# Complete transformer layer (layernorm, differential attention, routed two-expert FFN) in hand-synchronised code for all engines

A Trainium2 kernel in raw Bass, reviewed for correctness before it was run.

## The reference

~~~python
import numpy as np
import jax
import jax.numpy as jnp
def _softmax(x, axis=-1):
    return jax.nn.softmax(x, axis=axis)
def _gelu(x):
    return jax.nn.gelu(x, approximate=True)
def _silu(x):
    return jax.nn.silu(x)
def _sigmoid(x):
    return jax.nn.sigmoid(x)
def _layernorm(x, axis=-1, eps=1e-05):
    m = jnp.mean(x, axis=axis, keepdims=True)
    v = jnp.var(x, axis=axis, keepdims=True)
    return (x - m) / jnp.sqrt(v + eps)
def _scatter_add(tgt, idx, src, axis=0):
    return tgt.at[idx].add(src)
def _segment_sum(src, seg, n):
    return jax.ops.segment_sum(src, seg, n)
kernel_name = 'mk_prb_d1_jaxref_r8_79e585'
def setup_inputs(seed: int=0):
    np.random.seed(seed)
    _w = jnp.asarray
    def _L0_attn_setup():
        import jax, jax.numpy as jnp
        import numpy as np
        B, S, E, H, D = (1, 256, 128, 16, 64)
        LAM_INIT = 0.8
        LN_EPS = 1e-05
        key = jax.random.key(seed)
        ks = jax.random.split(key, 6)
        w = 0.02
        return {'X': jax.random.normal(ks[0], (B, S, E), dtype=jnp.float32), 'Wq': jax.random.normal(ks[1], (H, E, 2 * D), dtype=jnp.float32) * w, 'bq': jnp.zeros((H, 2 * D), dtype=jnp.float32), 'Wk': jax.random.normal(ks[2], (H, E, 2 * D), dtype=jnp.float32) * w, 'bk': jnp.zeros((H, 2 * D), dtype=jnp.float32), 'Wv': jax.random.normal(ks[3], (H, E, D), dtype=jnp.float32) * w, 'bv': jnp.zeros((H, D), dtype=jnp.float32), 'Wo': jax.random.normal(ks[4], (H * D, E), dtype=jnp.float32) * w, 'bo': jnp.zeros((E,), dtype=jnp.float32), 'gamma': jnp.ones((E,), dtype=jnp.float32), 'beta': jnp.zeros((E,), dtype=jnp.float32), 'lam': jnp.float32(0.5)}
    _L0_attn_in = _L0_attn_setup()
    def _L0_ffn_setup():
        import jax, jax.numpy as jnp
        import numpy as np
        from jax import lax
        B, N, D, H, E, K = (16, 128, 128, 512, 8, 2)
        key = jax.random.key(seed)
        ks = jax.random.split(key, 12)
        s = 0.02
        return {'x': jax.random.normal(ks[0], (B, N, D), jnp.float32), 'alpha': jnp.asarray(0.9, jnp.float32), 'w_gate': jax.random.normal(ks[1], (D, E), jnp.float32) * s, 'b_gate': jnp.zeros((E,), jnp.float32), 'W1m': jax.random.normal(ks[2], (D, H), jnp.float32) * s, 'b1m': jnp.zeros((H,), jnp.float32), 'W2m': jax.random.normal(ks[3], (H, D), jnp.float32) * s, 'b2m': jnp.zeros((D,), jnp.float32), 'W1e': jax.random.normal(ks[4], (E, D, H), jnp.float32) * s, 'b1e': jnp.zeros((E, H), jnp.float32), 'W2e': jax.random.normal(ks[5], (E, H, D), jnp.float32) * s, 'b2e': jnp.zeros((E, D), jnp.float32)}
    _L0_ffn_in = _L0_ffn_setup()
    _d = {'L0_attn_X': _L0_attn_in['X'], 'L0_attn_Wq': _L0_attn_in['Wq'], 'L0_attn_bq': _L0_attn_in['bq'], 'L0_attn_Wk': _L0_attn_in['Wk'], 'L0_attn_bk': _L0_attn_in['bk'], 'L0_attn_Wv': _L0_attn_in['Wv'], 'L0_attn_bv': _L0_attn_in['bv'], 'L0_attn_Wo': _L0_attn_in['Wo'], 'L0_attn_bo': _L0_attn_in['bo'], 'L0_attn_gamma': _L0_attn_in['gamma'], 'L0_attn_beta': _L0_attn_in['beta'], 'L0_attn_lam': _L0_attn_in['lam'], 'L0_ffn_alpha': _L0_ffn_in['alpha'], 'L0_ffn_w_gate': _L0_ffn_in['w_gate'], 'L0_ffn_b_gate': _L0_ffn_in['b_gate'], 'L0_ffn_W1m': _L0_ffn_in['W1m'], 'L0_ffn_b1m': _L0_ffn_in['b1m'], 'L0_ffn_W2m': _L0_ffn_in['W2m'], 'L0_ffn_b2m': _L0_ffn_in['b2m'], 'L0_ffn_W1e': _L0_ffn_in['W1e'], 'L0_ffn_b1e': _L0_ffn_in['b1e'], 'L0_ffn_W2e': _L0_ffn_in['W2e'], 'L0_ffn_b2e': _L0_ffn_in['b2e']}
    _x0 = _d['L0_attn_X']
    _d['L0_attn_X'] = jax.random.normal(jax.random.fold_in(jax.random.key(seed), 1), (2, 1024, 128), dtype=_x0.dtype)
    del _x0
    return _d
def reference(L0_attn_X, L0_attn_Wq, L0_attn_bq, L0_attn_Wk, L0_attn_bk, L0_attn_Wv, L0_attn_bv, L0_attn_Wo, L0_attn_bo, L0_attn_gamma, L0_attn_beta, L0_attn_lam, L0_ffn_alpha, L0_ffn_w_gate, L0_ffn_b_gate, L0_ffn_W1m, L0_ffn_b1m, L0_ffn_W2m, L0_ffn_b2m, L0_ffn_W1e, L0_ffn_b1e, L0_ffn_W2e, L0_ffn_b2e):
    def _L0_attn_ref(X, Wq, bq, Wk, bk, Wv, bv, Wo, bo, gamma, beta, lam):
        import jax, jax.numpy as jnp
        import numpy as np
        B, S, E, H, D = (1, 256, 128, 16, 64)
        LAM_INIT = 0.8
        LN_EPS = 1e-05
        Q = jnp.einsum('bse,hec->bhsc', X, Wq) + bq[None, :, None, :]
        K = jnp.einsum('bse,hec->bhsc', X, Wk) + bk[None, :, None, :]
        V = jnp.einsum('bse,hed->bhsd', X, Wv) + bv[None, :, None, :]
        d = Wv.shape[-1]
        Q1, Q2 = (Q[..., :d], Q[..., d:])
        K1, K2 = (K[..., :d], K[..., d:])
        s = 1.0 / jnp.sqrt(jnp.float32(d))
        A1 = jnp.einsum('bhqd,bhkd->bhqk', Q1, K1) * s
        A2 = jnp.einsum('bhqd,bhkd->bhqk', Q2, K2) * s
        P = jax.nn.softmax(A1, axis=-1) - lam * jax.nn.softmax(A2, axis=-1)
        O = jnp.einsum('bhqk,bhkd->bhqd', P, V)
        Ocat = jnp.transpose(O, (0, 2, 1, 3)).reshape(O.shape[0], O.shape[2], -1)
        Y = Ocat @ Wo + bo
        mu = jnp.mean(Y, axis=-1, keepdims=True)
        var = jnp.var(Y, axis=-1, keepdims=True)
        Yn = (Y - mu) * jax.lax.rsqrt(var + LN_EPS) * gamma + beta
        return Yn * (1.0 - LAM_INIT)
    def _L0_ffn_ref(x, alpha, w_gate, b_gate, W1m, b1m, W2m, b2m, W1e, b1e, W2e, b2e):
        import jax, jax.numpy as jnp
        import numpy as np
        from jax import lax
        B, N, D, H, E, K = (16, 128, 128, 512, 8, 2)
        main = jax.nn.gelu(x @ W1m + b1m) @ W2m + b2m
        logits = jnp.mean(x, axis=1) @ w_gate + b_gate
        probs = jax.nn.softmax(logits, axis=-1)
        top_vals, top_idx = lax.top_k(probs, K)
        gate_w = top_vals / jnp.sum(top_vals, axis=-1, keepdims=True)
        W1g = W1e[top_idx]
        b1g = b1e[top_idx]
        W2g = W2e[top_idx]
        b2g = b2e[top_idx]
        h = jax.nn.gelu(jnp.einsum('bnd,bkdh->bknh', x, W1g) + b1g[:, :, None, :])
        eo = jnp.einsum('bknh,bkhd->bknd', h, W2g) + b2g[:, :, None, :]
        expert_out = jnp.einsum('bk,bknd->bnd', gate_w, eo)
        a = jnp.clip(alpha, 0.1, 1.0)
        return a * main + (1.0 - a) * expert_out
    x = L0_attn_X
    xn = _layernorm(x, axis=-1)
    x = x + _L0_attn_ref(xn, L0_attn_Wq, L0_attn_bq, L0_attn_Wk, L0_attn_bk, L0_attn_Wv, L0_attn_bv, L0_attn_Wo, L0_attn_bo, L0_attn_gamma, L0_attn_beta, L0_attn_lam) + _L0_ffn_ref(xn, L0_ffn_alpha, L0_ffn_w_gate, L0_ffn_b_gate, L0_ffn_W1m, L0_ffn_b1m, L0_ffn_W2m, L0_ffn_b2m, L0_ffn_W1e, L0_ffn_b1e, L0_ffn_W2e, L0_ffn_b2e)
    return x
_drawn_inputs = setup_inputs
def setup_inputs(seed=0):
    import zlib
    import numpy as np
    out = dict(_drawn_inputs(seed))
    spreads = {'L0_attn_bq': (0.0, 0.8),
     'L0_attn_bk': (0.0, 2.0),
     'L0_attn_bv': (0.0, 0.74),
     'L0_attn_bo': (0.0, 0.282),
     'L0_attn_gamma': (1.0, 0.2),
     'L0_attn_beta': (0.0, 0.471),
     'L0_ffn_b_gate': (0.0, 0.763),
     'L0_ffn_b1m': (0.0, 0.404),
     'L0_ffn_b2m': (0.0, 0.1),
     'L0_ffn_b1e': (0.0, 0.8),
     'L0_ffn_b2e': (0.0, 0.8)}
    factors = {'L0_attn_Wq': 8.0,
     'L0_attn_Wk': 8.0,
     'L0_attn_Wv': 8.0,
     'L0_ffn_w_gate': 8.0,
     'L0_ffn_W1e': 8.0,
     'L0_ffn_W2e': 8.0}
    for name, (base, spread) in spreads.items():
        noise = np.random.default_rng([zlib.crc32(name.encode()), seed]).standard_normal(out[name].shape)
        drawn = base * np.exp(spread * noise) if base else spread * noise
        out[name] = jnp.asarray(drawn.astype(out[name].dtype))
    for name, factor in factors.items():
        out[name] = (out[name] * factor).astype(out[name].dtype)
    return out
~~~

## The kernel

A first version; none has passed the check yet.

The kernel computes the whole layer in one launch: pre-layernorm, 16-head differential attention over two batches of 1024 tokens, and a dense FFN mixed with two gated experts per batch, all added to the residual. Projections and scores use float32r matmuls on high/low splits, so they keep near-fp32 accuracy. Q, K and V are staged in DRAM scratch, and attention runs as a software pipeline of 256 query-tile steps with a peeled first trip, a dynamic loop, a peeled last trip and a drain. Expert weights are fetched by routed index and scaled while attention runs, and the output layernorm overlaps the FFN units.

~~~python
from contextlib import ExitStack
import concourse.bass as bass
from concourse import mybir
F32 = mybir.dt.float32
F32R = mybir.dt.float32r
U32 = mybir.dt.uint32
ALU = mybir.AluOpType
ACT = mybir.ActivationFunctionType
AX = mybir.AxisListType
P = 128
B, S, E = 2, 1024, 128
H, D = 16, 64
TOK = B * S
NT = TOK // P
TB = S // P
IT = B * H
STEPS = IT * TB
QB = 4
KC = S // P
HID, NEXP, TOPK = 512, 8, 2
HC = HID // P
SETS = 1 + B * TOPK
BANK = 512
UNITS = B * (1 + TOPK) * HC
SET_STEPS = 4 + 2 * SETS + 4 * B
BODY = 2 * TB
LN_EPS = 1e-5
OUT_SCALE = 0.2
QK_SCALE = 0.125
GELU_A, GELU_C = 0.044715, 0.7978845608028654
def build(nc, X, Wq, bq, Wk, bk, Wv, bv, Wo, bo, gamma, beta, lam,
          alpha, w_gate, b_gate, W1m, b1m, W2m, b2m, W1e, b1e, W2e, b2e, out):
    q_scratch = nc.dram_tensor("q_scratch", (IT, P, S), F32, kind="Internal").ap()
    k_scratch = nc.dram_tensor("k_scratch", (IT, P, S), F32, kind="Internal").ap()
    v_scratch = nc.dram_tensor("v_scratch", (IT, P, KC * D), F32, kind="Internal").ap()
    gate_scratch = nc.dram_tensor("gate_scratch", (1, B * TOPK), F32, kind="Internal").ap()
    with ExitStack() as ctx:
        def sb(name, cols, dt=F32):
            return ctx.enter_context(nc.sbuf_tensor(name, [P, cols], dt))
        def sem(name):
            return ctx.enter_context(nc.semaphore(name))
        x_all = sb("x_all", NT * E)
        x3 = x_all[:, :].rearrange("p (t e) -> p t e", e=E)
        xT_hi = sb("xT_hi", TOK, F32R)
        xT_lo = sb("xT_lo", TOK, F32R)
        y_acc = sb("y_acc", NT * E)
        y3 = y_acc[:, :].rearrange("p (t e) -> p t e", e=E)
        wo_dup = sb("wo_dup", H * E)
        wo3 = wo_dup[:, :].rearrange("p (h e) -> p h e", e=E)
        work = sb("work", 8192)
        pt = sb("pt", 8192)
        q_st = sb("q_st", 2 * 2 * S, F32R)
        k_hi = sb("k_hi", 2 * 2 * S, F32R)
        k_lo = sb("k_lo", 2 * 2 * S, F32R)
        v_h = sb("v_h", 2 * KC * D)
        p_mix = sb("p_mix", 2 * S)
        o_t = sb("o_t", 2 * BANK)
        ident = sb("ident", P)
        bv_bc = sb("bv_bc", H * D)
        wqk_raw = sb("wqk_raw", 2 * 2 * P)
        wqk_hi = sb("wqk_hi", 2 * 2 * P, F32R)
        wqk_lo = sb("wqk_lo", 2 * 2 * P, F32R)
        w1_raw = sb("w1_raw", SETS * HID)
        w2 = sb("w2", SETS * HC * E)
        bq_col = sb("bq_col", H)
        bk_col = sb("bk_col", H)
        b1_col = sb("b1_col", SETS * HC)
        b2_bc = sb("b2_bc", SETS * E)
        gb_bc = sb("gb_bc", 3 * E)
        small = sb("small", 512)
        top_idx = sb("top_idx", 8, U32)
        sum_x, mean_x, var_x = (small[:, i * NT:(i + 1) * NT] for i in range(3))
        std_x, rstd_x, tmp_x = (small[:, i * NT:(i + 1) * NT] for i in range(3, 6))
        rowsum = small[:, 96:100]
        mean_tok = small[:, 100:102]
        lam_neg = small[:, 102:103]
        a_mix = small[:, 103:104]
        a_rest = small[:, 104:105]
        coef = small[:, 105:105 + SETS]
        coef_half = small[:, 110:110 + SETS]
        gates = small[:, 116:120]
        logit, prob = small[0:B, 120:128], small[0:B, 128:136]
        lg_max, lg_sum = small[0:B, 136:137], small[0:B, 137:138]
        top8 = small[0:B, 138:146]
        gate_w = small[0:B, 146:148]
        bg_bc = small[0:B, 148:156]
        neg_max = small[:, 160:164]
        l_sum = small[:, 164:172]
        mix_c = small[:, 172:174]
        l_inv = small[:, 176:176 + 32]
        wg = small[:, 208:216]
        lam_in = small[:, 216:217]
        al_in = small[:, 217:218]
        bq_s = small[:, 224:240]
        raw_q, raw_k = work[:, 0:2 * S], work[:, 2 * S:4 * S]
        e_buf = work[:, 4 * S:8 * S].rearrange("p (n s t) -> p n s t", n=2, s=2)
        pt4 = pt[:, :].rearrange("p (n c q) -> p n c q", n=2, c=KC)
        qs4 = q_st[:, :].rearrange("p (n s t) -> p n s t", n=2, s=2)
        kh4 = k_hi[:, :].rearrange("p (n s t) -> p n s t", n=2, s=2)
        kl4 = k_lo[:, :].rearrange("p (n s t) -> p n s t", n=2, s=2)
        vh4 = v_h[:, :].rearrange("p (n c d) -> p n c d", n=2, c=KC)
        wv_raw = w1_raw[:, 0:H * D]
        wv_hi, wv_lo = k_hi[:, 0:H * D], k_lo[:, 0:H * D]
        v_st = [t[:, :].rearrange("p (h c d) -> p h c d", h=H, c=KC) for t in (pt, work)]
        qk_out = pt[:, :].rearrange("p (n w t) -> p n w t", n=2, w=2)
        w1_hi, w1_lo = q_st[:, 0:SETS * HID], k_hi[:, 0:SETS * HID]
        hidden = [pt[:, i * S:(i + 1) * S] for i in range(4)]
        z_buf = [work[:, i * S:(i + 1) * S] for i in range(2)]
        t_buf = [work[:, (2 + i) * S:(3 + i) * S] for i in range(2)]
        y_sq = p_mix[:, :].rearrange("p (t e) -> p t e", e=E)
        w1r3 = w1_raw[:, :].rearrange("p (s n) -> p s n", s=SETS)
        w24 = w2[:, :].rearrange("p (s c e) -> p s c e", s=SETS, c=HC)
        ps = ctx.enter_context(nc.psum_tensor("ps", [P, 8 * BANK], F32))
        slot = [ps[:, i * S:(i + 1) * S] for i in range(3)]
        pt_ps = ps[:, 6 * BANK:7 * BANK]
        o_ps = ps[:, 7 * BANK:8 * BANK]
        x_loaded = [sem(f"x_loaded{b}") for b in range(B)]
        small_loaded, bias_loaded = sem("small_loaded"), sem("bias_loaded")
        wv_loaded, wo_loaded, experts_loaded = sem("wv_loaded"), sem("wo_loaded"), sem("experts_loaded")
        id_ready, ln_step, sqrt_done = sem("id_ready"), sem("ln_step"), sem("sqrt_done")
        xn_ready, xt_ps, xt_hi, xt_lo = sem("xn_ready"), sem("xt_ps"), sem("xt_hi"), sem("xt_lo")
        wv_split, v_mm, v_evac = sem("wv_split"), sem("v_mm"), sem("v_evac")
        v_stored = [sem(f"v_stored{b}") for b in range(B)]
        route, route_mm, route_act = sem("route"), sem("route_mm"), sem("route_act")
        gates_out, gates_in, set_step = sem("gates_out"), sem("gates_in"), sem("set_step")
        bqs_ready = sem("bqs_ready")
        w_loaded = [sem(f"w_loaded{i}") for i in range(2)]
        w_split, q_mm, k_mm, q_evac, k_evac = (sem("w_split"), sem("q_mm"), sem("k_mm"), sem("q_evac"),
                                               sem("k_evac"))
        qk_stored = [sem(f"qk_stored{i}") for i in range(2)]
        raw_loaded = sem("raw_loaded")
        v_loaded = [sem(f"v_loaded{i}") for i in range(2)]
        khi_done, qhi_done, split_done = sem("khi_done"), sem("qhi_done"), sem("split_done")
        s_ready, max_done, exp_done = sem("s_ready"), sem("max_done"), sem("exp_done")
        recip_done, c_done, mix_done = sem("recip_done"), sem("c_done"), sem("mix_done")
        pt_ready, pt_evac = sem("pt_ready"), sem("pt_evac")
        pv_done, o_evac, y_mm, y_evac = sem("pv_done"), sem("o_evac"), sem("y_mm"), sem("y_evac")
        w1_split, h_mm, z_done, g_step = sem("w1_split"), sem("h_mm"), sem("z_done"), sem("g_step")
        tanh_done, h_done, out_mm, f_out = sem("tanh_done"), sem("h_done"), sem("out_mm"), sem("f_out")
        lny, lny_pool, lny_sqrt, res_ready = sem("lny"), sem("lny_pool"), sem("lny_sqrt"), sem("res_ready")
        stored = sem("stored")
        def after(eng, s, count):
            if not isinstance(count, int) or count > 0:
                eng.wait_ge(s, count)
        def now(g, k, lag=0):
            return not isinstance(g, int) or 0 <= g * BODY + k - lag < STEPS
        def attention(eng, step, lag):
            for k in range(BODY):
                step(0, k)
            with eng.Fori(1, STEPS // BODY - 1) as g:
                for k in range(BODY):
                    step(g, k)
            for k in range(BODY):
                step(STEPS // BODY - 1, k)
            for k in range(lag):
                step(STEPS // BODY, k)
        SLOT = [k % 3 for k in range(2 * BODY)]
        def last_user(k):
            return next(d for d in range(1, 2 * BODY + 1) if SLOT[(k - d) % (2 * BODY)] == SLOT[k])
        block = ctx.enter_context(nc.Block())
        @block.sync
        def _(sp):
            xv = X.rearrange("b (t p) e -> p (b t) e", p=P)
            for b in range(B):
                sp.dma_start(x3[:, b * TB:(b + 1) * TB, :], xv[:, b * TB:(b + 1) * TB, :]).then_inc(x_loaded[b], 16)
            sp.dma_start(wv_raw.rearrange("p (h d) -> p h d", h=H), Wv.rearrange("h e d -> e h d"))\
                .then_inc(wv_loaded, 16)
            sp.dma_start(bv_bc[:, :], bv.rearrange("h d -> (h d)").partition_broadcast(P)).then_inc(bias_loaded, 16)
            for i, v in enumerate((gamma, beta, bo)):
                sp.dma_start(gb_bc[:, i * E:(i + 1) * E], v.partition_broadcast(P)).then_inc(bias_loaded, 16)
            for half in range(2):
                sp.dma_start(wo3[half * D:(half + 1) * D, :, :], Wo.rearrange("(h d) e -> d h e", d=D))\
                    .then_inc(wo_loaded, 16)
            for b in range(B):
                sp.wait_ge(v_evac, 2 * TB * (b + 1))
                sp.dma_start(v_scratch[b * H:(b + 1) * H, :, :].rearrange("h p n -> p h n"),
                             (pt, work)[b][:, :].rearrange("p (h n) -> p h n", h=H)).then_inc(v_stored[b], 16)
            def store_qk(g, par):
                h = 2 * g + par
                sp.wait_ge(q_evac, 2 * h + 2)
                sp.dma_start(q_scratch.rearrange("(b h) p t -> h p b t", b=B)[bass.ds(h, 1), :, :, :]
                             .rearrange("o p b t -> (o p) b t"),
                             qk_out[:, par, 0, :].rearrange("p (b t) -> p b t", b=B)).then_inc(qk_stored[par], 16)
                sp.wait_ge(k_evac, 2 * h + 2)
                sp.dma_start(k_scratch.rearrange("(b h) p t -> h p b t", b=B)[bass.ds(h, 1), :, :, :]
                             .rearrange("o p b t -> (o p) b t"),
                             qk_out[:, par, 1, :].rearrange("p (b t) -> p b t", b=B)).then_inc(qk_stored[par], 16)
            with sp.Fori(0, H // 2) as g:
                for par in range(2):
                    store_qk(g, par)
            for par in range(2):
                sp.wait_ge(qk_stored[par], 32 * (H // 2))
            for b in range(B):
                sp.wait_ge(v_stored[b], 16)
            def load(i, par):
                after(sp, split_done, 2 * i)
                for half in range(2):
                    rows = slice(half * D, (half + 1) * D)
                    for dst, src in ((raw_q, q_scratch), (raw_k, k_scratch)):
                        sp.dma_start(dst[rows, :].rearrange("p (s t) -> p s t", s=2),
                                     src[bass.ds(i, 1), :, :].rearrange("o (s d) t -> (o d) s t", d=D))\
                            .then_inc(raw_loaded, 16)
                after(sp, pv_done, 2 * i - 2)
                sp.dma_start(v_h[:, par * KC * D:(par + 1) * KC * D],
                             v_scratch[bass.ds(i, 1), :, :].rearrange("o p n -> (o p) n"))\
                    .then_inc(v_loaded[par], 16)
            load(0, 0)
            load(1, 1)
            with sp.Fori(1, IT // 2) as g:
                for par in range(2):
                    load(2 * g + par, par)
            ov = out.rearrange("b (t p) e -> p (b t) e", p=P)
            for i in range(NT // 4):
                sp.wait_ge(f_out, i + 1)
                sp.dma_start(ov[:, 4 * i:4 * i + 4, :], y3[:, 4 * i:4 * i + 4, :]).then_inc(stored, 16)
            sp.wait_ge(stored, 16 * NT // 4)
        @block.gpsimd
        def _(pool):
            pool.memset(ident[:, :], 0.0).then_inc(id_ready, 1)
            pool.wait_ge(id_ready, 1)
            pool.affine_select(out=ident[:, :], in_=ident[:, :], compare_op=ALU.not_equal, fill=1.0,
                               base=0, pattern=[[-1, P]], channel_multiplier=1).then_inc(id_ready, 1)
            pool.dma_start(wg, w_gate).then_inc(small_loaded, 16)
            pool.dma_start(bg_bc, b_gate.partition_broadcast(B)).then_inc(small_loaded, 16)
            pool.dma_start(lam_in, lam.partition_broadcast(P)).then_inc(small_loaded, 16)
            pool.dma_start(al_in, alpha.partition_broadcast(P)).then_inc(small_loaded, 16)
            pool.wait_ge(wv_loaded, 16)
            pool.tensor_copy(wv_hi, wv_raw).then_inc(wv_split, 1)
            pool.wait_ge(wv_split, 1)
            pool.tensor_tensor(wv_lo, wv_raw, wv_hi.bitcast(F32), ALU.subtract).then_inc(wv_split, 1)
            def split_w(g, par, first):
                h = 2 * g + par
                sl = slice(par * 2 * P, (par + 1) * 2 * P)
                pool.wait_ge(w_loaded[par], 32 * g + 32)
                if not first:
                    pool.wait_ge(k_mm, 2 * h - 2)
                pool.tensor_copy(wqk_hi[:, sl], wqk_raw[:, sl]).then_inc(w_split, 1)
                pool.wait_ge(w_split, 2 * h + 1)
                pool.tensor_tensor(wqk_lo[:, sl], wqk_raw[:, sl], wqk_hi[:, sl].bitcast(F32), ALU.subtract)\
                    .then_inc(w_split, 1)
            for par in range(2):
                split_w(0, par, True)
            with pool.Fori(1, H // 2) as g:
                for par in range(2):
                    split_w(g, par, False)
            def load_set(s_, w1, b1, w2_, b2):
                pool.dma_start(w1r3[:, s_, :], w1).then_inc(experts_loaded, 16)
                pool.dma_start(w24[:, s_, :, :], w2_.rearrange("(c p) e -> p c e", p=P)).then_inc(experts_loaded, 16)
                pool.dma_start(b1_col[:, s_ * HC:(s_ + 1) * HC], b1).then_inc(experts_loaded, 16)
                pool.dma_start(b2_bc[:, s_ * E:(s_ + 1) * E], b2.partition_broadcast(P)).then_inc(experts_loaded, 16)
            pool.wait_ge(wv_split, 2)
            load_set(0, W1m, b1m, W2m, b2m)
            pool.wait_ge(route, 15)
            pool.dma_start(gate_scratch.rearrange("o (b k) -> (o b) k", b=B), gate_w).then_inc(gates_out, 16)
            for b in range(B):
                for c in range(TOPK):
                    e = pool.value_load(top_idx[b:b + 1, c:c + 1], min_val=0, max_val=NEXP - 1)
                    load_set(1 + TOPK * b + c, W1e[bass.ds(e, 1), :, :].rearrange("o a n -> (o a) n"),
                             b1e[bass.ds(e, 1), :, :].rearrange("o p c -> (o p) c"),
                             W2e[bass.ds(e, 1), :, :].rearrange("o n e -> (o n) e"),
                             b2e[bass.ds(e, 1), :].rearrange("o n -> (o n)"))
            pool.wait_ge(gates_out, 16)
            pool.dma_start(gates, gate_scratch.rearrange("o n -> (o n)").partition_broadcast(P))\
                .then_inc(gates_in, 16)
            def split_lo(i, par):
                pool.wait_ge(khi_done, i + 1)
                pool.tensor_tensor(k_lo[:, par * 2 * S:(par + 1) * 2 * S], raw_k,
                                   k_hi[:, par * 2 * S:(par + 1) * 2 * S].bitcast(F32), ALU.subtract)\
                    .then_inc(split_done, 1)
                pool.wait_ge(qhi_done, i + 1)
                low = q_st[D:P, par * 2 * S:(par + 1) * 2 * S]
                pool.tensor_tensor(low, raw_q[D:P, :], low.bitcast(F32), ALU.subtract).then_inc(split_done, 1)
            split_lo(0, 0)
            split_lo(1, 1)
            pool.wait_ge(gates_in, 16)
            pool.tensor_scalar(coef[:, 1:SETS], gates, a_rest, None, ALU.mult).then_inc(set_step, 1)
            pool.tensor_copy(coef[:, 0:1], a_mix).then_inc(set_step, 1)
            pool.wait_ge(set_step, 2)
            pool.tensor_scalar(coef_half, coef, 0.5, None, ALU.mult).then_inc(set_step, 1)
            pool.tensor_scalar(gb_bc[:, 0:2 * E], gb_bc[:, 0:2 * E], OUT_SCALE, None, ALU.mult).then_inc(set_step, 1)
            pool.wait_ge(experts_loaded, 64 * SETS)
            bias = b2_bc[:, :].rearrange("p (s e) -> p s e", s=SETS)
            done = 4
            for s_ in range(SETS):
                pool.tensor_scalar(bias[:, s_, :], bias[:, s_, :], coef[:, s_:s_ + 1], None, ALU.mult)\
                    .then_inc(set_step, 1)
                done += 1
            pool.wait_ge(set_step, done)
            for b in range(B):
                first = bias[:, 1 + TOPK * b, :]
                for v in (bias[:, 2 + TOPK * b, :], bias[:, 0, :], gb_bc[:, E:2 * E]):
                    pool.tensor_tensor(first, first, v, ALU.add).then_inc(set_step, 1)
                    done += 1
                    pool.wait_ge(set_step, done)
                xb = x3[:, b * TB:(b + 1) * TB, :]
                pool.tensor_tensor(xb, xb, first.unsqueeze(1).to_broadcast([P, TB, E]), ALU.add)\
                    .then_inc(set_step, 1)
                done += 1
            for s_ in range(SETS):
                part = w2[:, s_ * HC * E:(s_ + 1) * HC * E]
                pool.tensor_scalar(part, part, coef_half[:, s_:s_ + 1], None, ALU.mult).then_inc(set_step, 1)
                done += 1
            assert done == SET_STEPS
            with pool.Fori(1, IT // 2) as g:
                for par in range(2):
                    split_lo(2 * g + par, par)
            def bc_tok(v):
                return v.unsqueeze(2).to_broadcast([P, NT, E])
            pool.wait_ge(lny, 2)
            pool.tensor_tensor(y3, y3, bc_tok(mean_x), ALU.subtract).then_inc(lny_pool, 1)
            pool.wait_ge(lny_pool, 1)
            pool.tensor_tensor(y_sq, y3, y3, ALU.mult).then_inc(lny_pool, 1)
            pool.wait_ge(lny, 8)
            pool.tensor_tensor(y3, y3, bc_tok(rstd_x), ALU.mult).then_inc(lny_pool, 1)
            pool.wait_ge(lny_pool, 3)
            pool.tensor_tensor(y3, y3, gb_bc[:, 0:E].unsqueeze(1).to_broadcast([P, NT, E]), ALU.mult)\
                .then_inc(lny_pool, 1)
            pool.wait_ge(lny_pool, 4)
            pool.tensor_tensor(y3, y3, x3, ALU.add).then_inc(res_ready, 1)
        @block.tensor
        def _(pe):
            pe.wait_ge(id_ready, 2)
            for i in range(NT):
                if i % 8 == 0:
                    pe.wait_ge(xn_ready, i // 8 + 1)
                mm = pe.transpose(ps[:, i * P:(i + 1) * P], p_mix[:, i * E:(i + 1) * E], ident[:, :])
                if i % 4 == 3:
                    mm.then_inc(xt_ps, 1)
            pe.wait_ge(wv_split, 2)
            for i in range(NT):
                for hv in range(2):
                    u = 2 * i + hv
                    bank = 4 + u % 4
                    if u % 8 == 0:
                        pe.wait_ge(xt_lo, i // 4 + 1)
                    after(pe, v_evac, u - 3)
                    for j, (a, w) in enumerate(((xT_hi, wv_hi), (xT_lo, wv_hi), (xT_hi, wv_lo))):
                        mm = pe.matmul(ps[:, bank * BANK:(bank + 1) * BANK], a[:, i * P:(i + 1) * P],
                                       w[:, hv * BANK:(hv + 1) * BANK], start=j == 0, stop=j == 2)
                    mm.then_inc(v_mm, 1)
            pe.wait_ge(route, 2)
            pe.wait_ge(small_loaded, 64)
            pe.matmul(ps[0:B, 0:NEXP], mean_tok, wg, start=True, stop=True).then_inc(route_mm, 1)
            pe.wait_ge(v_evac, 2 * NT)
            pe.wait_ge(route, 3)
            def project(g, par, first):
                h = 2 * g + par
                pe.wait_ge(w_split, 2 * h + 2)
                for w, evac, mm_sem in ((0, q_evac, q_mm), (1, k_evac, k_mm)):
                    for half in range(2):
                        if not first:
                            pe.wait_ge(evac, 2 * h - 1 + half)
                        for j, (wt, a) in enumerate(((wqk_hi, xT_hi), (wqk_lo, xT_hi), (wqk_hi, xT_lo))):
                            c0 = (par * 2 + w) * P
                            for q in range(2):
                                col = half * S + q * BANK
                                mm = pe.matmul(ps[:, w * 2 * S + col:w * 2 * S + col + BANK],
                                               wt[:, c0:c0 + P], a[:, col:col + BANK], start=j == 0, stop=j == 2)
                        mm.then_inc(mm_sem, 1)
            project(0, 0, True)
            project(0, 1, False)
            with pe.Fori(1, H // 2) as g:
                for par in range(2):
                    project(g, par, False)
            pe.wait_ge(q_evac, 2 * H)
            pe.wait_ge(k_evac, 2 * H)
            def scores(g, k, s):
                tile = 2 * k + s
                n = g * BODY + k
                after(pe, exp_done, 2 * n + s + 1 - last_user(tile))
                par, q0 = k // TB, (k % TB) * P
                for j, kk in enumerate((kh4, kl4)):
                    for half in range(2):
                        cols = slice(half * BANK, (half + 1) * BANK)
                        mm = pe.matmul(slot[SLOT[tile]][:, cols], qs4[:, par, s, q0:q0 + P], kk[:, par, s, cols],
                                       start=j == 0, stop=j == 1)
                mm.then_inc(s_ready, 1)
            def turn(g, k, half):
                n = g * BODY + k - 2
                if half == 0:
                    pe.wait_ge(mix_done, n + 1)
                after(pe, pt_evac, 2 * n + half)
                for c in range(4):
                    col = (k % 2) * S + (half * 4 + c) * P
                    mm = pe.transpose(pt_ps[:, c * P:(c + 1) * P], p_mix[:, col:col + P], ident[:, :])
                mm.then_inc(pt_ready, 1)
            def pv(g, kb, c0):
                blk = g * (BODY // QB) + kb - 1
                if c0 == 0:
                    pe.wait_ge(pt_evac, 2 * QB * (blk + 1))
                    after(pe, y_evac, blk)
                    if kb % 2 == 1:
                        pe.wait_ge(v_loaded[kb // 2], 16 * (g + 1))
                for c in (c0, c0 + 1):
                    half = c % 2
                    mm = pe.matmul(o_ps[half * D:(half + 1) * D, :], vh4[:, ((kb - 1) // 2) % 2, c, :],
                                   pt4[:, (kb - 1) % 2, c, :], start=c < 2, stop=c >= KC - 2,
                                   skip_group_check=True)
                if c0 == KC - 2:
                    mm.then_inc(pv_done, 1)
            def out_proj(g, kb):
                head = (g * 2 + kb // 2 - 1) % H
                pe.wait_ge(o_evac, g * (BODY // QB) + kb - 1)
                for t in range(QB):
                    col = (kb % 2) * BANK + t * P
                    mm = pe.matmul(o_ps[:, t * E:(t + 1) * E], o_t[:, col:col + P],
                                   wo_dup[:, bass.ds(head * E, E)], start=True, stop=True, skip_group_check=True)
                mm.then_inc(y_mm, 1)
            def step(g, k):
                kb, j = divmod(k, QB)
                if now(g, k):
                    if k % TB == 0:
                        pe.wait_ge(split_done, 2 * (g * 2 + k // TB) + 2)
                    scores(g, k, 0)
                if now(g, k, 2):
                    turn(g, k, 0)
                if j == 0 and now(g, k, 2 * QB):
                    out_proj(g, kb)
                if j in (2, 3) and now(g, k - j, QB):
                    pv(g, kb, 4 * (j - 2))
                if now(g, k):
                    scores(g, k, 1)
                if now(g, k, 2):
                    turn(g, k, 1)
                if j in (2, 3) and now(g, k - j, QB):
                    pv(g, kb, 4 * (j - 2) + 2)
            pe.wait_ge(wo_loaded, 32)
            attention(pe, step, QB + 1)
            pe.wait_ge(w1_split, 2)
            def hidden_mm(u):
                b, i = divmod(u, (1 + TOPK) * HC)
                f, c = divmod(i, HC)
                col = (0 if f == 0 else TOPK * b + f) * HID + c * P
                after(pe, z_done, u - 1)
                for j, (w, a) in enumerate(((w1_hi, xT_hi), (w1_lo, xT_hi), (w1_hi, xT_lo))):
                    for half in range(2):
                        t0 = b * S + half * BANK
                        mm = pe.matmul(slot[u % 2][:, half * BANK:(half + 1) * BANK], w[:, col:col + P],
                                       a[:, t0:t0 + BANK], start=j == 0, stop=j == 2)
                mm.then_inc(h_mm, 1)
            def output_mm(u):
                b, i = divmod(u, (1 + TOPK) * HC)
                f, c = divmod(i, HC)
                pe.wait_ge(h_done, u + 1)
                for t in range(TB):
                    out_ps = ps[:, (4 + 2 * b) * BANK + t * E:(4 + 2 * b) * BANK + (t + 1) * E]
                    mm = pe.matmul(out_ps, hidden[u % 4][:, t * P:(t + 1) * P],
                                   w24[:, 0 if f == 0 else TOPK * b + f, c, :],
                                   start=i == 0 and t % 4 == 0, stop=i == (1 + TOPK) * HC - 1,
                                   skip_group_check=True)
                mm.then_inc(out_mm, 1)
            pe.wait_ge(y_evac, STEPS // QB)
            for u in range(UNITS + 2):
                if u < UNITS:
                    hidden_mm(u)
                if u >= 2:
                    if u == 2:
                        pe.wait_ge(set_step, SET_STEPS)
                    output_mm(u - 2)
        @block.scalar
        def _(act):
            act.dma_start(bq_col[:, :], bq).then_inc(bias_loaded, 16)
            act.dma_start(bk_col[:, :], bk).then_inc(bias_loaded, 16)
            def load_w(g, par):
                h = 2 * g + par
                for w, src in enumerate((Wq, Wk)):
                    c0 = (par * 2 + w) * P
                    act.dma_start(wqk_raw[:, c0:c0 + P],
                                  src[bass.ds(h, 1), :, :].rearrange("o e c -> (o e) c")).then_inc(w_loaded[par], 16)
            load_w(0, 0)
            load_w(0, 1)
            for b in range(B):
                act.wait_ge(ln_step, 10 * b + 6)
                act.activation(std_x[:, b * TB:(b + 1) * TB], var_x[:, b * TB:(b + 1) * TB], ACT.Sqrt)\
                    .then_inc(sqrt_done, 1)
            for i in range(NT // 4):
                act.wait_ge(xt_ps, i + 1)
                act.activation(xT_hi[:, i * BANK:(i + 1) * BANK], ps[:, i * BANK:(i + 1) * BANK], ACT.Copy,
                               accum_out=rowsum[:, i:i + 1]).then_inc(xt_hi, 1)
            act.wait_ge(bias_loaded, 96)
            act.mul(bq_s, bq_col[:, :], QK_SCALE).then_inc(bqs_ready, 1)
            act.wait_ge(bqs_ready, 1)
            act.wait_ge(route, 5)
            act.activation(prob, logit, ACT.Exp, bias=lg_max, scale=1.0, accum_out=lg_sum).then_inc(route_act, 1)
            act.wait_ge(v_stored[0], 16)
            def evac_q(g, par, first):
                h = 2 * g + par
                if not first:
                    act.wait_ge(qk_stored[par], 32 * g)
                for half in range(2):
                    act.wait_ge(q_mm, 2 * h + half + 1)
                    act.activation(qk_out[:, par, 0, half * S:(half + 1) * S], ps[:, half * S:(half + 1) * S],
                                   ACT.Identity, bias=bq_s[:, bass.ds(h, 1)], scale=QK_SCALE).then_inc(q_evac, 1)
            def next_w(g, par):
                act.wait_ge(w_split, 2 * (2 * g + par) + 2)
                load_w(g + 1, par)
            for par in range(2):
                next_w(0, par)
                evac_q(0, par, True)
            with act.Fori(1, H // 2 - 1) as g:
                for par in range(2):
                    next_w(g, par)
                    evac_q(g, par, False)
            for par in range(2):
                evac_q(H // 2 - 1, par, False)
            for par in range(2):
                act.wait_ge(qk_stored[par], 32 * (H // 2))
            act.wait_ge(v_stored[1], 16)
            def q_high(i, par):
                act.wait_ge(raw_loaded, 64 * (i + 1))
                after(act, s_ready, 2 * TB * (i - 1))
                act.activation(q_st[:, par * 2 * S:(par + 1) * 2 * S], raw_q, ACT.Copy).then_inc(qhi_done, 1)
            def exps(g, k, s):
                n = g * BODY + k
                act.wait_ge(max_done, 2 * n + s + 1)
                if s == 0:
                    after(act, mix_done, n - 1)
                m, l = (k % 2) * 2 + s, (k % 4) * 2 + s
                act.activation(e_buf[:, k % 2, s, :], slot[SLOT[2 * k + s]], ACT.Exp, bias=neg_max[:, m:m + 1],
                               scale=1.0, accum_out=l_sum[:, l:l + 1]).then_inc(exp_done, 1)
            def evac_pt(g, k, half):
                kb, j = divmod(k - 2, QB)
                if half == 0 and j == 0:
                    after(act, pv_done, g * (BODY // QB) + kb - 1)
                act.wait_ge(pt_ready, 2 * (g * BODY + k - 2) + half + 1)
                act.activation(pt4[:, kb % 2, half * 4:half * 4 + 4, j * P:(j + 1) * P],
                               pt_ps.rearrange("p (c q) -> p c q", c=4), ACT.Copy).then_inc(pt_evac, 1)
            def step(g, k):
                kb, j = divmod(k, QB)
                if j == 0 and now(g, k, 2 * QB):
                    act.wait_ge(pv_done, g * (BODY // QB) + kb - 1)
                    act.activation(o_t[:, (kb % 2) * BANK:(kb % 2 + 1) * BANK], o_ps, ACT.Copy).then_inc(o_evac, 1)
                if now(g, k, 2):
                    evac_pt(g, k, 0)
                if now(g, k):
                    exps(g, k, 0)
                if now(g, k, 2):
                    evac_pt(g, k, 1)
                if now(g, k):
                    exps(g, k, 1)
                if k % TB == 1 and now(g, k, -TB):
                    q_high(g * 2 + k // TB + 1, (k // TB + 1) % 2)
            q_high(0, 0)
            attention(act, step, QB + 1)
            for u in range(UNITS + 1):
                if u == UNITS // 3:
                    act.wait_ge(lny, 4)
                    act.activation(std_x, var_x, ACT.Sqrt).then_inc(lny_sqrt, 1)
                if u < UNITS:
                    b, i = divmod(u, (1 + TOPK) * HC)
                    f, c = divmod(i, HC)
                    col = (0 if f == 0 else TOPK * b + f) * HC + c
                    if u == 0:
                        act.wait_ge(set_step, SET_STEPS)
                    act.wait_ge(h_mm, u + 1)
                    after(act, h_done, u - 1)
                    act.activation(z_buf[u % 2], slot[u % 2], ACT.Identity, bias=b1_col[:, col:col + 1], scale=1.0)
                    act.activation(t_buf[u % 2], slot[u % 2], ACT.Square, bias=b1_col[:, col:col + 1], scale=1.0)\
                        .then_inc(z_done, 1)
                if u >= 1:
                    act.wait_ge(g_step, 2 * u)
                    act.activation(t_buf[(u - 1) % 2], t_buf[(u - 1) % 2], ACT.Tanh, scale=GELU_C)\
                        .then_inc(tanh_done, 1)
        @block.vector
        def _(dve):
            xn3 = p_mix[:, :].rearrange("p (t e) -> p t e", e=E)
            sq3 = work[:, 0:S].rearrange("p (t e) -> p t e", e=E)
            def inv_std(t, s, base):
                dve.reciprocal(rstd_x[:, t], std_x[:, t]).then_inc(s, 1)
                dve.wait_ge(s, base + 1)
                dve.tensor_tensor(tmp_x[:, t], rstd_x[:, t], rstd_x[:, t], ALU.mult).then_inc(s, 1)
                dve.wait_ge(s, base + 2)
                dve.scalar_tensor_tensor(out=tmp_x[:, t], in0=tmp_x[:, t], scalar=-0.5, in1=var_x[:, t],
                                         op0=ALU.mult, op1=ALU.mult).then_inc(s, 1)
                dve.wait_ge(s, base + 3)
                dve.scalar_tensor_tensor(out=rstd_x[:, t], in0=tmp_x[:, t], scalar=1.5, in1=rstd_x[:, t],
                                         op0=ALU.add, op1=ALU.mult).then_inc(s, 1)
            for b in range(B):
                t = slice(b * TB, (b + 1) * TB)
                o = 10 * b
                dve.wait_ge(x_loaded[b], 16)
                dve.tensor_reduce(sum_x[:, t], x3[:, t, :], AX.X, ALU.add).then_inc(ln_step, 1)
                dve.wait_ge(ln_step, o + 1)
                dve.tensor_scalar(mean_x[:, t], sum_x[:, t], 1.0 / E, None, ALU.mult).then_inc(ln_step, 1)
                dve.wait_ge(ln_step, o + 2)
                dve.tensor_tensor(xn3[:, t, :], x3[:, t, :],
                                  mean_x[:, t].unsqueeze(2).to_broadcast([P, TB, E]), ALU.subtract)\
                    .then_inc(ln_step, 1)
                dve.wait_ge(ln_step, o + 3)
                dve.tensor_tensor(sq3, xn3[:, t, :], xn3[:, t, :], ALU.mult).then_inc(ln_step, 1)
                dve.wait_ge(ln_step, o + 4)
                dve.tensor_reduce(sum_x[:, t], sq3, AX.X, ALU.add).then_inc(ln_step, 1)
                dve.wait_ge(ln_step, o + 5)
                dve.tensor_scalar(var_x[:, t], sum_x[:, t], 1.0 / E, LN_EPS, ALU.mult, ALU.add)\
                    .then_inc(ln_step, 1)
                dve.wait_ge(sqrt_done, b + 1)
                inv_std(t, ln_step, o + 6)
                dve.wait_ge(ln_step, o + 10)
                dve.tensor_tensor(xn3[:, t, :], xn3[:, t, :],
                                  rstd_x[:, t].unsqueeze(2).to_broadcast([P, TB, E]), ALU.mult)\
                    .then_inc(xn_ready, 1)
            for i in range(NT // 4):
                dve.wait_ge(xt_hi, i + 1)
                dve.tensor_tensor(xT_lo[:, i * BANK:(i + 1) * BANK], ps[:, i * BANK:(i + 1) * BANK],
                                  xT_hi[:, i * BANK:(i + 1) * BANK].bitcast(F32), ALU.subtract).then_inc(xt_lo, 1)
            dve.tensor_tensor(mean_tok, rowsum[:, 0:4:2], rowsum[:, 1:4:2], ALU.add).then_inc(route, 1)
            dve.wait_ge(route, 1)
            dve.tensor_scalar(mean_tok, mean_tok, 1.0 / S, None, ALU.mult).then_inc(route, 1)
            dve.wait_ge(bias_loaded, 96)
            bv3 = bv_bc[:, :].rearrange("p (h d) -> p h d", d=D)
            for u in range(2 * NT):
                i, hv = divmod(u, 2)
                bank = 4 + u % 4
                dve.wait_ge(v_mm, u + 1)
                dve.tensor_tensor(v_st[i // TB][:, hv * 8:(hv + 1) * 8, i % TB, :],
                                  ps[:, bank * BANK:(bank + 1) * BANK].rearrange("p (h d) -> p h d", d=D),
                                  bv3[:, hv * 8:(hv + 1) * 8, :], ALU.add).then_inc(v_evac, 1)
            dve.wait_ge(route_mm, 1)
            dve.tensor_tensor(logit, ps[0:B, 0:NEXP], bg_bc, ALU.add).then_inc(route, 1)
            dve.wait_ge(route, 3)
            dve.tensor_reduce(lg_max, logit, AX.X, ALU.max, negate=True).then_inc(route, 1)
            dve.tensor_scalar(a_mix, al_in, 0.1, 1.0, ALU.max, ALU.min).then_inc(route, 1)
            dve.wait_ge(route_act, 1)
            dve.reciprocal(lg_sum, lg_sum).then_inc(route, 1)
            dve.wait_ge(route, 6)
            dve.tensor_scalar(prob, prob, lg_sum, None, ALU.mult).then_inc(route, 1)
            dve.wait_ge(route, 7)
            dve.max(top8, prob).then_inc(route, 1)
            dve.wait_ge(route, 8)
            dve.max_index(top_idx[0:B, :], top8, prob).then_inc(route, 1)
            dve.tensor_tensor(lg_sum, top8[:, 0:1], top8[:, 1:2], ALU.add).then_inc(route, 1)
            dve.wait_ge(route, 10)
            dve.reciprocal(lg_sum, lg_sum).then_inc(route, 1)
            dve.wait_ge(route, 11)
            dve.tensor_scalar(gate_w, top8[:, 0:TOPK], lg_sum, None, ALU.mult).then_inc(route, 1)
            dve.tensor_scalar(lam_neg, lam_in, -1.0, None, ALU.mult).then_inc(route, 1)
            dve.tensor_scalar(a_rest, a_mix, -1.0, 1.0, ALU.mult, ALU.add).then_inc(route, 1)
            dve.tensor_copy(y3, gb_bc[:, 2 * E:3 * E].unsqueeze(1).to_broadcast([P, NT, E])).then_inc(route, 1)
            dve.wait_ge(v_stored[0], 16)
            def evac_k(g, par, first):
                h = 2 * g + par
                if not first:
                    dve.wait_ge(qk_stored[par], 32 * g)
                for half in range(2):
                    dve.wait_ge(k_mm, 2 * h + half + 1)
                    dve.tensor_scalar(qk_out[:, par, 1, half * S:(half + 1) * S],
                                      ps[:, 2 * S + half * S:2 * S + (half + 1) * S],
                                      bk_col[:, bass.ds(h, 1)], None, ALU.add).then_inc(k_evac, 1)
            for par in range(2):
                evac_k(0, par, True)
            with dve.Fori(1, H // 2) as g:
                for par in range(2):
                    evac_k(g, par, False)
            def k_high(i, par):
                dve.wait_ge(raw_loaded, 64 * (i + 1))
                after(dve, s_ready, 2 * TB * (i - 1))
                dve.tensor_copy(k_hi[:, par * 2 * S:(par + 1) * 2 * S], raw_k).then_inc(khi_done, 1)
            def row_max(g, k, s):
                m = (k % 2) * 2 + s
                dve.wait_ge(s_ready, 2 * (g * BODY + k) + s + 1)
                dve.tensor_reduce(neg_max[:, m:m + 1], slot[SLOT[2 * k + s]], AX.X, ALU.max, negate=True)\
                    .then_inc(max_done, 1)
            def step(g, k):
                kb, j = divmod(k, QB)
                m, km = g * BODY + k - 1, (k - 1) % BODY
                l, r, e = (km % 4) * 2, km * 2, km % 2
                if now(g, k):
                    row_max(g, k, 0)
                if now(g, k, 1):
                    dve.wait_ge(exp_done, 2 * m + 2)
                    dve.reciprocal(l_inv[:, r:r + 2], l_sum[:, l:l + 2]).then_inc(recip_done, 1)
                if now(g, k):
                    row_max(g, k, 1)
                if now(g, k, 1):
                    dve.wait_ge(recip_done, m + 1)
                    dve.scalar_tensor_tensor(out=mix_c[:, e:e + 1], in0=l_sum[:, l:l + 1], scalar=lam_neg,
                                             in1=l_inv[:, r + 1:r + 2], op0=ALU.mult, op1=ALU.mult)\
                        .then_inc(c_done, 1)
                    dve.wait_ge(c_done, m + 1)
                    after(dve, pt_ready, 2 * m - 2)
                    dve.scalar_tensor_tensor(out=p_mix[:, e * S:(e + 1) * S], in0=e_buf[:, e, 1, :],
                                             scalar=mix_c[:, e:e + 1], in1=e_buf[:, e, 0, :],
                                             op0=ALU.mult, op1=ALU.add).then_inc(mix_done, 1)
                if k % TB == 1 and now(g, k, -TB):
                    k_high(g * 2 + k // TB + 1, (k // TB + 1) % 2)
                if j == 0 and now(g, k, 2 * QB):
                    dve.wait_ge(y_mm, g * (BODY // QB) + kb - 1)
                    tile0 = (g * 2 + kb // 2 - 1) // H * TB + (kb % 2) * QB
                    for t in range(QB):
                        tile = y_acc[:, bass.ds((tile0 + t) * E, E)]
                        r1 = (((kb - 2) * QB + t) % BODY) * 2
                        add = dve.scalar_tensor_tensor(out=tile, in0=o_ps[:, t * E:(t + 1) * E],
                                                       scalar=l_inv[:, r1:r1 + 1], in1=tile,
                                                       op0=ALU.mult, op1=ALU.add)
                    add.then_inc(y_evac, 1)
            k_high(0, 0)
            attention(dve, step, QB + 1)
            dve.wait_ge(set_step, SET_STEPS)
            dve.tensor_copy(w1_hi, w1_raw[:, :]).then_inc(w1_split, 1)
            dve.wait_ge(w1_split, 1)
            dve.tensor_tensor(w1_lo, w1_raw[:, :], w1_hi.bitcast(F32), ALU.subtract).then_inc(w1_split, 1)
            dve.wait_ge(y_evac, STEPS // QB)
            dve.tensor_reduce(sum_x, y3, AX.X, ALU.add).then_inc(lny, 1)
            dve.wait_ge(lny, 1)
            dve.tensor_scalar(mean_x, sum_x, 1.0 / E, None, ALU.mult).then_inc(lny, 1)
            for u in range(UNITS + 1):
                if u < UNITS:
                    z, t = z_buf[u % 2], t_buf[u % 2]
                    dve.wait_ge(z_done, u + 1)
                    dve.tensor_scalar(t, t, GELU_A, 1.0, ALU.mult, ALU.add).then_inc(g_step, 1)
                    dve.wait_ge(g_step, 2 * u + 1)
                    dve.tensor_tensor(t, t, z, ALU.mult).then_inc(g_step, 1)
                if u >= 1:
                    z, t = z_buf[(u - 1) % 2], t_buf[(u - 1) % 2]
                    dve.wait_ge(tanh_done, u)
                    after(dve, out_mm, u - 4)
                    dve.scalar_tensor_tensor(out=hidden[(u - 1) % 4], in0=t, scalar=1.0, in1=z,
                                             op0=ALU.add, op1=ALU.mult).then_inc(h_done, 1)
                if u == UNITS // 4:
                    dve.wait_ge(lny_pool, 2)
                    dve.tensor_reduce(sum_x, y_sq, AX.X, ALU.add).then_inc(lny, 1)
                    dve.wait_ge(lny, 3)
                    dve.tensor_scalar(var_x, sum_x, 1.0 / E, LN_EPS, ALU.mult, ALU.add).then_inc(lny, 1)
                if u == UNITS // 3 + 1:
                    dve.wait_ge(lny_sqrt, 1)
                    inv_std(slice(0, NT), lny, 4)
                for b in range(B):
                    if u == min((b + 1) * UNITS // B + 3, UNITS):
                        for quad in range(2):
                            if b == 0 and quad == 0:
                                dve.wait_ge(res_ready, 1)
                            dve.wait_ge(out_mm, (b + 1) * UNITS // B)
                            i = 2 * b + quad
                            bank = ps[:, (4 + i) * BANK:(5 + i) * BANK]
                            part = y_acc[:, i * BANK:(i + 1) * BANK]
                            dve.tensor_tensor(part, part, bank, ALU.add).then_inc(f_out, 1)
_INS = ["L0_attn_X", "L0_attn_Wq", "L0_attn_bq", "L0_attn_Wk", "L0_attn_bk", "L0_attn_Wv", "L0_attn_bv",
        "L0_attn_Wo", "L0_attn_bo", "L0_attn_gamma", "L0_attn_beta", "L0_attn_lam", "L0_ffn_alpha",
        "L0_ffn_w_gate", "L0_ffn_b_gate", "L0_ffn_W1m", "L0_ffn_b1m", "L0_ffn_W2m", "L0_ffn_b2m",
        "L0_ffn_W1e", "L0_ffn_b1e", "L0_ffn_W2e", "L0_ffn_b2e"]
def kernel(**inputs):
    import numpy as np
    import concourse.bacc as bacc
    from concourse.bass_utils import run_bass_kernel_spmd
    nc = bacc.Bacc("TRN2", target_bir_lowering=False, num_devices=1)
    arrays, args = {}, []
    for name in _INS:
        a = np.asarray(inputs[name])
        if name in ("L0_attn_bq", "L0_attn_bk"):
            a = a.T
        elif name in ("L0_ffn_b1m", "L0_ffn_b1e"):
            a = np.swapaxes(a.reshape(a.shape[:-1] + (HC, P)), -1, -2)
        a = np.ascontiguousarray(a)
        arrays[f"in_{name}"] = a
        args.append(nc.dram_tensor(f"in_{name}", a.shape, mybir.dt.from_np(a.dtype), kind="ExternalInput").ap())
    args.append(nc.dram_tensor("out", (B, S, E), F32, kind="ExternalOutput").ap())
    build(nc, *args)
    r = run_bass_kernel_spmd(nc, [arrays], core_ids=[0])
    return r.results[0]["out"]
~~~

## The check

The check is the build for the chip, then a run in the instruction-level simulator with its race detector on. The run must end, and the outputs must be finite and agree with the reference within bounds. The ways it can end:

A. it passes
B. a data race: two accesses to the same memory (SBUF, PSUM or DRAM) that nothing orders, a PSUM bank conflict among them
C. a semaphore race: a wait that different increments can meet, or an increment or clear that is not ordered with a wait and can change what the wait sees
D. deadlock or hang: instructions wait on each other for ever, whether the build finds the cycle, the simulator stops, or the run times out
E. NaN or inf turns up in an output or on the way
F. wrong values: finite, but they differ from the reference by more than the check allows
G. a read of memory that was never written or still holds another tile's data, or an access out of bounds
H. the build refuses the kernel: no space, an operand or instruction that the hardware rules do not allow, or a check of the builder such as low-precision accumulation
I. the chip stops the program with an error

## The review, before the run

**Space.** The SBUF tensors total 52,412 fp32 columns, or 209,648 bytes per partition. The Trainium skill's SBUF page gives about 208 KiB usable (212,992), so they fit with about 3 KB to spare. `ps` takes all eight PSUM banks.

**Score slots.** `SLOT` is `k % 3` over 32 tiles, so tile 30 uses slot 0, tile 31 uses slot 1, and the next trip starts at slot 0 again. `last_user` gives 2, 2, 5 for tiles 0, 1, 2 and 3 for the rest. The wait `2 * n + s + 1 - last_user(tile)` is therefore the exact `exp_done` count of the slot's last reader. At n=16 PE waits for 31, the exp of step 15, s=0. ACT reaches that without needing anything from PE step 16, so there is no cycle.

**Pipeline buffers.**
- `p_mix`: the mix of step m waits `pt_ready` 2m-2, which covers the transposes of m-2.
- `e_buf`: exps wait `mix_done` n-1.
- `pt4`: evacuation waits `pv_done` 4g+kb-1, the block two earlier.
- `pt_ps`: each half waits `pt_evac` 2n+half.
- `o_ps`: pv, then `o_evac`, then out_proj, `y_mm`, `y_evac`; the next pv waits `y_evac` blk.
- `l_inv`: 16 step pairs, each read at most 8 steps later.
- `neg_max` and `l_sum` are covered by DVE's `exp_done` wait and ACT's `max_done` wait.

**Drain.** With lag 5, g=16 performs turns 254 and 255, pv of block 63 at k=2 and 3, and out_proj of block 63 at k=4. `y_evac` ends at 64, as `STEPS // QB` expects.

**Item loads.** `raw_loaded` reaches 64(i+1). Load i waits `split_done` 2i, which requires both ACT's and DVE's reads. The V load waits `pv_done` 2i-2. The split buffers wait `s_ready` 16(i-1). Loads of item i+1 never need a later attention step, so SP, Pool, ACT and DVE cannot lock each other.

**Aliases.**
- `wv_hi`/`wv_lo` in `k_hi`/`k_lo` are dead after `v_mm`, which DVE waits for.
- `pt` passes from V staging to `qk_out` behind `v_stored[0]`, then to `pt4` behind both `qk_stored`.
- `work` passes to raw and `e_buf` behind `v_stored[1]`.
- `w1_hi`/`w1_lo` overwrite `q_st`/`k_hi` only after `y_mm` 64.

**Semaphores.** DMA semaphores shared by several transfers are waited only at totals, among them 96, 64, 320, and 32 per projection round. `route` counts to 15, `set_step` to 4+5+8+5 = 22, `ln_step` to 10 per batch and `lny` to 8. `lam_neg` has no direct wait, but DVE's `qk_stored` waits follow its own later `k_evac` increments.

**PSUM accumulation.** The pv halves occupy different quadrants, so their `start` flags do not interfere. In `output_mm`, `start=i == 0 and t % 4 == 0` clears a bank once. The other three column groups then overwrite on clear bits, as the skill's PSUM page describes.

**FFN.** z and t reuse waits `h_done` u-1, and `hidden` reuse waits `out_mm` u-4. Batch 0 finishes at u=15 after `out_mm` 12, which PE reaches in iteration 13. The layernorm steps at u=6, 8 and 9 follow each other without a cycle.

**Mathematics.** `mix_c` is -lam·l1/l2, and the 1/l1 is applied per token after Wo. `q_st` holds q_hi over q_lo against duplicated K, so two matmuls give all four products. The 0.5 of GELU sits in `coef_half`; 0.2·beta and the output biases go into `x3`. `ascontiguousarray` makes the scalars shape (1,), which suits `partition_broadcast`. `l_sum` is at least 1, so its reciprocal is safe.

**Least trusted.** `rearrange("o (s d) t -> (o d) s t", d=D)` merges a size-1 dim of stride 131,072 with d, whose span is 65,536. It is valid only if the builder ignores unit dims; the other `(o x)` merges are contiguous anyway. Next come the pointer scalars with register offsets (`bq_s[:, bass.ds(h, 1)]`, `bk_col[:, bass.ds(h, 1)]`) and symbolic `%` and `//` in `out_proj` and `tile0`. These are questions of builder support; no ordering or value fault was found.

A 64%, B 8%, C 3%, D 4%, E 2%, F 6%, G 2%, H 10%, I 1%.

Forecast: A

## The result

The version failed with a data race.

~~~text
RaceCondition: Serialization hazard (Pool instruction with Q7 core 4 reading SBUF partitions 64-79 then Pool instruction with Q7 core 0 reading SBUF partitions 64-79): the earlier instruction is Pool instruction #68 and engine Pool is only synchronized with Pool instructions through #45 when the current instruction issues; two Q7 cores both reading, or both writing, the same 16 SBUF partitions at the same time can corrupt data and hang the Pool engine (seen on trn2 hardware). Make the Pool engine wait for the earlier instruction's completion before it issues the current one.
Earlier instruction:
I-343 :  PL TensorTensor wait:S[khi_done]>=1 out=[dt.float32r@k_lo_set:[[4096, 128], [1, 2048]]] in=[dt.float32@work_set+2048:[[8192, 128], [1, 2048]], dt.float32@k_hi_set:[[4096, 128], [1, 2048]]] op=AluOpType.subtract  update:S[split_done]++1
Current instruction:
I-345 :  PL TensorTensor wait:S[qhi_done]>=1 out=[dt.float32r@q_st_set+262144:[[4096, 64], [1, 2048]]] in=[dt.float32@work_set+524288:[[8192, 64], [1, 2048]], dt.float32@q_st_set+262144:[[4096, 64], [1, 2048]]] op=AluOpType.subtract  update:S[split_done]++1
~~~

## The repair

A later version passed the same check. Against the failing version:

~~~diff
--- before.py
+++ after.py
@@ -92,6 +92,8 @@
         lam_in = small[:, 216:217]
         al_in = small[:, 217:218]
         bq_s = small[:, 224:240]
+        bq_now = small[:, 240:242]
+        zero = small[:, 242:243]
         raw_q, raw_k = work[:, 0:2 * S], work[:, 2 * S:4 * S]
         e_buf = work[:, 4 * S:8 * S].rearrange("p (n s t) -> p n s t", n=2, s=2)
         pt4 = pt[:, :].rearrange("p (n c q) -> p n c q", n=2, c=KC)
@@ -123,7 +125,7 @@
         v_stored = [sem(f"v_stored{b}") for b in range(B)]
         route, route_mm, route_act = sem("route"), sem("route_mm"), sem("route_act")
         gates_out, gates_in, set_step = sem("gates_out"), sem("gates_in"), sem("set_step")
-        bqs_ready = sem("bqs_ready")
+        bqs_ready, bq_col_ready = sem("bqs_ready"), sem("bq_col_ready")
         w_loaded = [sem(f"w_loaded{i}") for i in range(2)]
         w_split, q_mm, k_mm, q_evac, k_evac = (sem("w_split"), sem("q_mm"), sem("k_mm"), sem("q_evac"),
                                                sem("k_evac"))
@@ -224,6 +226,7 @@
             pool.dma_start(bg_bc, b_gate.partition_broadcast(B)).then_inc(small_loaded, 16)
             pool.dma_start(lam_in, lam.partition_broadcast(P)).then_inc(small_loaded, 16)
             pool.dma_start(al_in, alpha.partition_broadcast(P)).then_inc(small_loaded, 16)
+            pool.memset(zero, 0.0).then_inc(id_ready, 1)
             pool.wait_ge(wv_loaded, 16)
             pool.tensor_copy(wv_hi, wv_raw).then_inc(wv_split, 1)
             pool.wait_ge(wv_split, 1)
@@ -234,10 +237,12 @@
                 pool.wait_ge(w_loaded[par], 32 * g + 32)
                 if not first:
                     pool.wait_ge(k_mm, 2 * h - 2)
-                pool.tensor_copy(wqk_hi[:, sl], wqk_raw[:, sl]).then_inc(w_split, 1)
+                pool.tensor_tensor(wqk_hi[:, sl], wqk_raw[:, sl], zero.to_broadcast([P, 2 * P]), ALU.subtract)\
+                    .then_inc(w_split, 1)
                 pool.wait_ge(w_split, 2 * h + 1)
                 pool.tensor_tensor(wqk_lo[:, sl], wqk_raw[:, sl], wqk_hi[:, sl].bitcast(F32), ALU.subtract)\
                     .then_inc(w_split, 1)
+            pool.wait_ge(id_ready, 3)
             for par in range(2):
                 split_w(0, par, True)
             with pool.Fori(1, H // 2) as g:
@@ -268,8 +273,10 @@
                                    k_hi[:, par * 2 * S:(par + 1) * 2 * S].bitcast(F32), ALU.subtract)\
                     .then_inc(split_done, 1)
                 pool.wait_ge(qhi_done, i + 1)
+                pool.wait_ge(split_done, 2 * i + 1)
                 low = q_st[D:P, par * 2 * S:(par + 1) * 2 * S]
                 pool.tensor_tensor(low, raw_q[D:P, :], low.bitcast(F32), ALU.subtract).then_inc(split_done, 1)
+                pool.wait_ge(split_done, 2 * i + 2)
             split_lo(0, 0)
             split_lo(1, 1)
             pool.wait_ge(gates_in, 16)
@@ -485,12 +492,14 @@
             act.wait_ge(v_stored[0], 16)
             def evac_q(g, par, first):
                 h = 2 * g + par
+                act.activation(bq_now[:, par:par + 1], bq_s[:, bass.ds(h, 1)], ACT.Copy).then_inc(bq_col_ready, 1)
                 if not first:
                     act.wait_ge(qk_stored[par], 32 * g)
+                act.wait_ge(bq_col_ready, h + 1)
                 for half in range(2):
                     act.wait_ge(q_mm, 2 * h + half + 1)
                     act.activation(qk_out[:, par, 0, half * S:(half + 1) * S], ps[:, half * S:(half + 1) * S],
-                                   ACT.Identity, bias=bq_s[:, bass.ds(h, 1)], scale=QK_SCALE).then_inc(q_evac, 1)
+                                   ACT.Identity, bias=bq_now[:, par:par + 1], scale=QK_SCALE).then_inc(q_evac, 1)
             def next_w(g, par):
                 act.wait_ge(w_split, 2 * (2 * g + par) + 2)
                 load_w(g + 1, par)
~~~

## Which parts matter

Each of these was run through the same check:

- only the part of the repair at lines 95 to 95 (from `raw_q, raw_k = work[:, 0:2 * S], work[:, 2 * S:4 * S]`) of the failing version: failed with a data race, as before
- only the part of the repair at lines 126 to 126 (from `bqs_ready = sem("bqs_ready")`) of the failing version: failed with a data race, as before
- only the part of the repair at lines 241 to 241 (from `for par in range(2):`) of the failing version: deadlocked ("DeadlockException: Deadlock detected! / simulate(): machine quiescent with 44 timeline(s) still parked — deadlock: /   core 0 I-189: parked on SemWait { wait: SyncWait { sync_type: semaphore, id: 107, ant_name: Some("id_ready"), wait_mode: sem_ge_imm, wait_value: Some(3), wait_reg: None }, receive_overhead_ns: 8 }")
- only the part of the repair at lines 271 to 273 (from `low = q_st[D:P, par * 2 * S:(par + 1) * 2 * S]`) of the failing version: passed the check

## Why

**The fault.** It lies in `split_lo`, where Pool issues two subtractions in a row. The first is `pool.tensor_tensor(k_lo[...], raw_k, ...)` on partitions 0–127. The second is `pool.tensor_tensor(low, raw_q[D:P, :], low.bitcast(F32), ALU.subtract)` with `low = q_st[D:P, ...]`, on partitions 64–127. Between them stands only `pool.wait_ge(qhi_done, i + 1)`.

**The reported pair.** I-343 waits `khi_done` >= 1 and I-345 waits `qhi_done` >= 1, so both belong to `split_lo(0, 0)`. The offsets 524288 = 64 × 8192 in `work` and 262144 = 64 × 4096 in `q_st` put the second at partition 64.

The message has core 4 reading partitions 64–79 in the first instruction and core 0 reading them in the second. It therefore counts the cores from each instruction's start partition. No bytes are shared: the first touches `raw_k`, `k_hi` and `k_lo`, the second `raw_q` and `q_st`. The conflict is two cores on the same partitions at once.

**Why nothing orders them.** `qhi_done` comes from ACT's `q_high`, which waits on `raw_loaded` and `s_ready`. Neither requires the `k_lo` subtraction of the same item to be finished. That subtraction posts `split_done`, but Pool did not wait for it. The gap exists for all 32 items; the tool stopped at the first.

**What removes it.** The part at lines 271 to 273 passed alone. It adds two waits:

- `pool.wait_ge(split_done, 2 * i + 1)` stands before the `low` subtraction. Only Pool's two subtractions in `split_lo` increment `split_done`, two per item, so this count requires the `k_lo` subtraction of item i to be complete. It closes the reported pair on every item.
- `pool.wait_ge(split_done, 2 * i + 2)` makes the shifted instruction finish before the next Pool instruction, which starts at partition 0 again.

By the code, most of those return transitions were already ordered. The `k_lo` of item i+1 waits for `khi_done`, which needs `raw_loaded`, which needs SP's load behind `split_done` 2(i+1). After the last item, `lny` follows all of attention. The exception is after `split_lo(1, 1)`: `pool.wait_ge(gates_in, 16)` says nothing about `low`, and the `coef` multiplication on all 128 partitions follows. There the second wait is needed by the same rule.

This is a cure and not a silencing. The waits are on completion, which is what the message asks for.

**What has nothing to do with it.** The new views `bq_now` and `zero`, applied together, left the race in place, and so did the semaphore `bq_col_ready`, applied alone. `pool.wait_ge(id_ready, 3)` alone deadlocks. Pool's `memset` and `affine_select` of `ident` give two increments earlier in the same stream. The third comes from `pool.memset(zero, 0.0)`, absent from that trial, so Pool waits for an increment that no instruction makes.

The change of `tensor_copy` to a subtraction of `zero`, and the staging of the query bias in `bq_now`, were not run separately. They are not needed for this check, since the version with only lines 271 to 273 passed without them.

**Not settled.** The two waits were run only together; either one alone is not run. Why the later version also changed the weight split and the bias is not shown.

## On a chip

The tool message says that two Q7 cores reading the same 16 partitions at once can corrupt data and hang the Pool engine, "seen on trn2 hardware"; no run on a chip is shown for this kernel. The Trainium skill's GPSIMD page supports the missing order, since consecutive Pool instructions are no barrier between the cores. The harm it describes is a stale read of another core's write, and it gives core k partitions 16k to 16k+15 without naming a shift with the start partition. So for two reads, and for the shift itself, the claim rests on the tool message.

## The review in hindsight

The review missed the fault. It said of the loads "Load i waits `split_done` 2i, which requires both ACT's and DVE's reads" and concluded that "no ordering or value fault was found". The statement about the loads is right, but it is the only use of `split_done` that the review discusses. It did not ask whether Pool's own two subtractions were ordered, so two instructions in one queue on disjoint buffers passed without a check.

The shift was in view: the review itself noted that "`q_st` holds q_hi over q_lo". The slice `q_st[D:P, ...]` starts at partition 64; it and `raw_q[D:P, :]` in the same instruction are the only operands of Pool's compute instructions that do not start at partition 0. The GPSIMD page warns that Pool instructions do not hold back one another's cores. That the cores shift with the start partition is known here only from the tool message, but together these were reason to check the instruction before `low` and the one after it. That check shows that `qhi_done` does not cover the first neighbour and that, after `split_lo(1, 1)`, `gates_in` does not cover the second.

The places named as least trusted did no harm: the `(o d)` merge, the register-offset scalars and the symbolic `%` and `//` were all still present in the trial that passed.

## What to carry to other kernels

On Pool, treat a change of start partition between consecutive compute instructions as a hazard even when they share no bytes, because another Q7 core may then serve the same 16 partitions. List every Pool operand that does not start at partition 0, and find the wait that orders it after the instruction before it and before the instruction after it. A wait on another engine's semaphore counts only if the awaited increment had to wait, directly or through other engines, for the earlier Pool instruction to complete.
